# A change to a kernel

A Trainium2 kernel in raw Bass. Each change is traced through the code before it is run; then its result is given, and at the end why.

## The inputs

From the reference program:

~~~python
kernel_name = 'mk_decoder_postln_d1_seqx_r4_7f9eba'
~~~

The reference program's inputs, by name, type and shape:

~~~text
x: float32 [32, 112, 256]
ctx_1024: float32 [32, 375, 256]
mask_BxSxS2_ff0: float32 [32, 112, 375]
L0_attn_norm1_w: float32 [256]
L0_attn_in_proj_w: float32 [1064, 256]
L0_attn_conv_w: float32 [544, 1, 4]
L0_attn_conv_b: float32 [544]
L0_attn_A_param: float32 [8, 16]
L0_attn_dt_bias: float32 [8]
L0_attn_D_skip: float32 [8]
L0_attn_out_proj_w: float32 [256, 512]
L0_attn_out_proj_b: float32 [256]
L0_attn_norm2_w: float32 [256]
L0_attn_fc1_w: float32 [1024, 256]
L0_attn_fc1_b: float32 [1024]
L0_attn_fc2_w: float32 [256, 1024]
L0_attn_fc2_b: float32 [256]
L0_xattn_ln_g: float32 [256]
L0_xattn_ln_b: float32 [256]
L0_xattn_cln_g: float32 [256]
L0_xattn_cln_b: float32 [256]
L0_xattn_Wq: float32 [256, 1024]
L0_xattn_Wkv: float32 [256, 128]
L0_xattn_Wout: float32 [1024, 256]
L0_xattn_W1: float32 [256, 2048]
L0_xattn_W2: float32 [1024, 256]
L0_ffn_w1: float32 [1024, 256]
L0_ffn_b1: float32 [1024]
L0_ffn_w2: float32 [256, 1024]
L0_ffn_b2: float32 [256]
~~~

## The kernel

This version passes the check below. Parts that the changes do not touch are left out, as marked.

~~~python
from contextlib import ExitStack
import numpy as np
import concourse.bass as bass
from concourse import mybir
FP32 = mybir.dt.float32
INT32 = mybir.dt.int32
FP16 = mybir.dt.float16
FP8 = mybir.dt.float8e4
ALU = mybir.AluOpType
ACT = mybir.ActivationFunctionType
B, S, D = 32, 112, 256
J = 375
GB = 4
NG = B // GB
T = GB * S
KD = D // 128
# ... lines 17 to 25 left out
KH = HID // 128
HA, DH = 16, 64
KA = HA * DH // 128
JT, JP = 3, 125
MAGIC = float(0x5F3759DF)
RMS_EPS, LN_EPS, BC_EPS = 1e-6, 1e-5, 1e-6
XR = 3
LOG1P = [float(c) for c in np.polynomial.chebyshev.Chebyshev.interpolate(
    lambda w: np.log1p(w) / w, 10, domain=[1e-9, 1]).convert(kind=np.polynomial.Polynomial).coef]
class Count:
    def __init__(self, sem, per, first=0, apart=None):
        self.sem, self.per, self.first, self.apart = sem, per, first, apart
    def value(self, i, k):
        return i * self.per + (k + self.first)
def hold(eng, count, i, k=0, apart=None):
    v = count.value(i, k)
    if isinstance(v, int) and v <= 0:
        return
    eng.wait_ge(count.sem, v)
    if apart is not None:
        eng.sem_inc(apart, 1)
RSQRT = 10
# ... lines 48 to 58 left out
LN = 3 * GB + 1 + RSQRT
# ... lines 60 to 65 left out
        self.nc, self.at = nc, at
# ... lines 67 to 71 left out
def mixer(nc, ctx0, PS, ident, i_in, x_dram, xm_dram, bc_roots, w):
# ... lines 73 to 106 left out
    X = sb("m_X", [S, XR, GB, D])
    bo = sb("bo", [S, D])
    bf2 = sb("bf2", [S, D])
    xs = sb("m_xs", [S, GB, D])
# ... lines 111 to 114 left out
    st = sb("m_st", [S, 80])
    rr = sb("m_rr", [S, 20])
    bn = sb("m_bn", [S, GB, 6])
    mv = sb("m_mv", [S, GB, 2])
# ... lines 119 to 122 left out
    def count(name, per):
        return Count(ctx0.enter_context(nc.semaphore(name)), per)
# ... lines 125 to 193 left out
    def token(i, b):
        return X[:, i % XR, b, :]
    def sync(sp, early_loads):
        def tokens_in(i):
            sp.dma_start(X[:, i % XR, :, :], x_dram[i * GB:(i + 1) * GB, :, :].rearrange("b s d -> s b d")).then_inc(x_in[i % XR].sem, 16)
# ... lines 199 to 201 left out
        def spread_roots(i):
            sp.wait_ge(a_rr.sem, a_rr.value(i, a_rr.per))
# ... lines 204 to 235 left out
    def tensor(pe, column_means):
        def turn_tokens(i):
            pe.wait_ge(a_nv.sem, a_nv.value(i, a_nv.per))
# ... lines 239 to 243 left out
            for k in range(KD):
                for b in range(GB):
                    last = pe.transpose(bank(tokens_at(i) + k)[:, b * S:(b + 1) * S], xs[:, b, k * 128:(k + 1) * 128], ident[0:S, 0:S])
# ... lines 247 to 268 left out
        def squared_sums(i):
            hold(pe, b_yt, i - 1, b_yt.per)
# ... lines 271 to 280 left out
        def turn_u(i):
            pe.wait_ge(a_si.sem, a_si.value(i, a_si.per))
# ... lines 283 to 288 left out
        def scan(i):
            pe.wait_ge(a_uTc.sem, a_uTc.value(i, GB))
            pe.wait_ge(a_Lm.sem, a_Lm.value(i, a_Lm.per))
            pe.wait_ge(a_R.sem, a_R.value(i, a_R.per))
# ... lines 293 to 332 left out
        def turn_mixed(i):
            pe.wait_ge(b_nv.sem, b_nv.value(i, b_nv.per))
            for k in range(KD):
                for b in range(GB):
                    last = pe.transpose(bank(turned_at(i) + k)[:, b * S:(b + 1) * S], xs[:, b, k * 128:(k + 1) * 128], ident[0:S, 0:S])
# ... lines 338 to 351 left out
        def down(i, b0=0, b1=GB):
            if b0 == 0:
                pe.wait_ge(b_yt.sem, b_yt.value(min(i + 1, LAST), b_yt.per))
# ... lines 355 to 416 left out
    def scalar(act):
# ... lines 418 to 422 left out
        def squares_a(i):
# ... lines 424 to 426 left out
            square_sums(i, lambda b: token(i, b), a_sq, st[:, 0:4])
        def scaled_a(i):
            if i == 0:
                act.wait_ge(a_r0.sem, a_r0.per)
            else:
                act.wait_ge(a_rr.sem, a_rr.value(i - 1, a_rr.per))
            hold(act, a_xt, i - 1, 1)
            hold(act, b_xt, i - 2, 1)
            for b in range(GB):
                act.activation(xs[:, b, :], token(i, b), ACT.Copy, scale=rr[:, b:b + 1]).then_inc(a_nv.sem, 1)
# ... lines 437 to 441 left out
        def squares_b(i):
            act.wait_ge(b_x1.sem, b_x1.value(i, 4))
            hold(act, a_sq, min(i + 2, NG - 1), GB)
            square_sums(i, lambda b: x1[:, i % XR, b, :], b_sq, st[:, 4:8])
# ... lines 446 to 451 left out
        def step_relu(i):
            hold(act, a_Lm, i - 1, a_Lm.per)
# ... lines 454 to 462 left out
        def bc_parts(i):
# ... lines 464 to 466 left out
            hold(act, a_si, i - 1, a_si.per)
            tanh_half(i, 0, BCa[:, 0, :], a_cv, 3)
            tanh_half(i, 1, BCa[:, 1, :], a_cv, 6)
            hold(act, a_R, i - 1, a_R.per)
# ... lines 471 to 487 left out
        def heads(i, part):
            if part == 0:
                act.wait_ge(a_L.sem, a_L.value(i, 2))
                hold(act, b_mt, i - 1, b_mt.per)
            for n in range(2 * part, 2 * part + 2):
                c, h = divmod(n, HG)
# ... lines 494 to 535 left out
        act.dma_start(X[:, 0, :, :], x_dram[0:GB, :, :].rearrange("b s d -> s b d")).then_inc(x_in[0].sem, 16)
# ... lines 537 to 565 left out
    def vector(dve, mean_weights, centred):
        def roots(i):
            sums, v, y, t = st[:, 0:8], st[:, 8:28], rr[:, :], st[:, 28:48]
# ... lines 569 to 574 left out
            dve.tensor_scalar(v[:, 16:20], mv[:, :, 1], LN_EPS, None, ALU.add).then_inc(a_rr.sem, 1)
# ... lines 576 to 578 left out
        def roots_last():
            v, y, t = st[:, 8:12], rr[:, GB:2 * GB], st[:, 28:32]
            dve.wait_ge(b_sq.sem, b_sq.value(NG - 1, GB))
            dve.tensor_scalar(v, st[:, 4:8], 1.0 / D, RMS_EPS, ALU.mult, ALU.add).then_inc(b_lr.sem, 1)
            dve.wait_ge(b_lr.sem, 1)
            rsqrt(dve, v, y, t, b_lr, 0, 1)
        def roots_result(i, k):
            v, y, t = st[:, 8:12], rr[:, 16:20], st[:, 28:32]
            dve.wait_ge(b_ln.sem, b_ln.value(i, 2 * GB))
            dve.tensor_scalar(v, mv[:, :, 1], LN_EPS, None, ALU.add).then_inc(b_lr.sem, 1)
            dve.wait_ge(b_lr.sem, b_lr.value(k, 1))
            rsqrt(dve, v, y, t, b_lr, k, 1)
        def roots_first():
            v, y, t = st[:, 8:12], rr[:, 0:4], st[:, 28:32]
            dve.wait_ge(a_sq.sem, a_sq.value(0, GB))
            dve.tensor_scalar(v, st[:, 0:4], 1.0 / D, RMS_EPS, ALU.mult, ALU.add).then_inc(a_r0.sem, 1)
            dve.wait_ge(a_r0.sem, 1)
            rsqrt(dve, v, y, t, a_r0, 0, 1)
        def scaled_b(i):
            hold(dve, a_xt, min(i + 1, NG - 1), 1)
            for b in range(GB):
                dve.tensor_scalar(xs[:, b, :], x1[:, i % XR, b, :], rr[:, GB + b:GB + b + 1], None, ALU.mult).then_inc(b_nv.sem, 1)
# ... lines 601 to 625 left out
        def softplus(i):
            dve.wait_ge(a_abs.sem, a_abs.value(i, 2))
            hold(dve, a_ch, i - 1, a_ch.per)
# ... lines 629 to 652 left out
        def scale_bc(i):
# ... lines 654 to 657 left out
            dve.wait_ge(a_dt.sem, a_dt.value(i, a_dt.per))
# ... lines 659 to 662 left out
        def left(i):
            dve.wait_ge(a_ch.sem, a_ch.value(i, a_ch.per))
            dve.wait_ge(a_dB.sem, a_dB.value(i, 3))
            hold(dve, a_Lm, i - 1, a_Lm.per)
# ... lines 667 to 694 left out
        def mixed_b(i):
            hold(dve, x_out[i % XR], i // XR)
            for c in range(2):
                dve.wait_ge(b_op.sem, b_op.value(i, 2 * c + 2))
                dst = x1[:, i % XR, 2 * c:2 * c + 2, :]
                dve.tensor_tensor(dst, bank(6 + c)[0:S, :].rearrange("p (b d) -> p b d", d=D), X[:, i % XR, 2 * c:2 * c + 2, :], ALU.add).then_inc(b_x1.sem, 1)
                dve.wait_ge(b_x1.sem, b_x1.value(i, 2 * c + 1))
                dve.tensor_tensor(dst, dst, bo[:, :].unsqueeze(1).to_broadcast([S, 2, D]), ALU.add).then_inc(b_x1.sem, 1)
        def result_b(i):
# ... lines 704 to 711 left out
            norm_stats(dve, i, lambda b: x1[:, i % XR, b, :], bn, mv, b_ln, GB, ready=ready)
        def normed_result(i):
            for b in range(GB):
                dst = x1[:, i % XR, b, :]
                dve.tensor_scalar(dst, dst, mv[:, b, 0:1], rr[:, 16 + b:17 + b], ALU.subtract, ALU.mult).then_inc(b_out.sem, 1)
# ... lines 717 to 736 left out
        dve.memset(st[:, 4:8], 1.0).then_inc(s_one.sem, 1)
        dve.memset(mv[:, :, :], 1.0).then_inc(s_one.sem, 1)
# ... lines 739 to 782 left out
        def result_mean():
            for b in range(GB):
                dve.wait_ge(b_ln.sem, b_ln.value(LAST, b + 1))
                dve.bn_aggr(mv[:, b, :], bn[:, b, :]).then_inc(b_ln.sem, 1)
        return scaled_last, results, roots_result, normed_result, result_half, result_mean
    def gpsimd(pool):
        def chain(i):
            F, G = Fb[:, :, :], Gb[:, :, :]
            pool.wait_ge(a_dt.sem, a_dt.value(i, a_dt.per))
# ... lines 792 to 816 left out
        def right(i):
            F = Fb[:, :, :].rearrange("p c (b j l) -> p c b j l", b=GB, l=Q)
            G = Gb[:, :, :].rearrange("p c (b j l) -> p c b j l", b=GB, l=Q)
            pool.wait_ge(a_ch.sem, a_ch.value(i, a_ch.per))
# ... lines 821 to 834 left out
            hold(pool, b_mt, i - 1, b_mt.per)
# ... lines 836 to 854 left out
        def residuals_b(i):
            pool.wait_ge(b_nv.sem, b_nv.value(i, b_nv.per))
            for c in range(2):
                dst = x1[:, i % XR, 2 * c:2 * c + 2, :]
                pool.tensor_tensor(dst, dst, X[:, i % XR, 2 * c:2 * c + 2, :], ALU.add).then_inc(b_r.sem, 1)
# ... lines 860 to 865 left out
        pool.memset(gm[:, 1], 0.0).then_inc(s_zero.sem, 1)
        pool.wait_ge(s_zero.sem, 4)
        pool.wait_ge(s_acol.sem, 2)
        chain(0)
        right(0)
        for i in range(NG):
            if i + 1 < NG:
                chain(i + 1)
                right(i + 1)
            if i + 1 == NG:
                pool.wait_ge(s_w2.sem, 5 * 16)
            residuals_b(i)
    return sync, tensor, scalar, vector, gpsimd
ROWS = 128
NP = HA // 2 * S // ROWS
STEPS = GB * NP
U = 2 * STEPS
SLOT = 4
MISC = (6, 7, 4, 5)
# ... lines 885 to 891 stand in the diff
JW = JC * BLK
AHEAD_BY = 2
RING = NP + AHEAD_BY
V_AT, V_TAKEN = (1, 2), 3
V_BANKS = (2, 3, 4, 5)
UP_BANKS = (0, 2, 3, 4)
# ... lines 898 to 904 stand in the diff
def schedule():
    at = {(p, s): [] for p in range(STEPS) for s in "XY"}
    at[0, "X"] += [("query", 4), ("query", 5)]
    at[1, "X"] += [("query", 6)]
    at[2, "X"] += [("query", 7)]
    at[6, "X"] += [("gate", 0)]
    at[6, "Y"] += [("value", 0)]
    at[7, "X"] += [("gate", 1)]
    at[7, "Y"] += [("value", 1)]
    at[10, "X"] += [("gate", 2)]
    at[11, "X"] += [("value", 2)]
    at[13, "X"] += [("gate", 4)]
    at[13, "Y"] += [("back", 0), ("back", 1), ("value", 3)]
    at[14, "X"] += [("value", 4)]
    at[14, "Y"] += [("gate", 5)]
    at[15, "X"] += [("value", 5)]
    at[16, "X"] += [("gate", 6)]
    at[17, "X"] += [("value", 6)]
    at[17, "Y"] += [("gate", 7)]
    at[18, "X"] += [("value", 7)]
    at[19, "X"] += [("ftoken", 0), ("ftoken", 1)]
# ... lines 926 to 930 left out
    at[25, "X"] += [("token", 0), ("token", 1)]
    at[25, "Y"] += [("down", 0)]
    at[26, "X"] += [("query", 0)]
    at[26, "Y"] += [("down", 1)]
    at[27, "X"] += [("query", 1), ("query", 2)]
    at[27, "Y"] += [("query", 3)]
    for b in range(GB):
        at[(b - 1) % GB * NP + NP - 2, "Y" if b == 3 else "X"].insert(0, ("kv", b))
    return at
def schedule_first(at):
    first = {place: [piece for piece in at[place] if piece[0] not in ("gate", "value")] for place in at}
# ... lines 942 to 952 left out
START = [("token", 0), ("token", 1), ("mlp", 0), ("mlp", 1), ("query", 0), ("mlp", 2), ("query", 1), ("mlp", 3), ("query", 2),
# ... lines 954 to 959 left out
SEAT = {"gate": (3, 3) + (1,) * 6, "value": (2, 2, 2) + (0,) * 5, "out": (1, 0), "kv": (2, 2, 2, 1), "query": (1, 0, 1, 2, 3, 2, 0, 0),
        "back": (2, 3), "ftoken": (2, 3), "token": (2, 3), "down": (0, 0), "up": (0, 1) * 4}
# ... lines 962 to 965 left out
def ordered(it):
    at = AT_FIRST if it == 0 else AT
    return [(p, piece) for p in range(STEPS) for s in "XY" for piece in at[p, s]
            if not (it == 0 and piece in BEHIND) and not (it == NG - 1 and piece in AHEAD)]
WHERE = {it: {piece: p for p, piece in ordered(it)} for it in range(NG)}
def last_on(it, k, before):
# ... lines 972 to 974 left out
    return last_on(it - 1, k, STEPS) if it > 0 else None
class Seats:
    def __init__(self):
        body, opening = ([x for p in range(STEPS) for s in "XY" for x in at[p, s] if x[0] != "out" or x[2] == KA - 1] for at in (AT, AT_FIRST))
        self.start, _ = self.places(STARTED, True)
        self.first, n0 = self.places([("start",) + x for x in STARTED] + [x for x in opening if x not in BEHIND])
        self.body, self.per = self.places(body)
        self.last, _ = self.places([x for x in body if x not in AHEAD])
        self.base = [n0[k] - self.per[k] for k in range(SEATS)]
    def places(self, order, start=False):
        n, at = [0] * SEATS, {}
# ... lines 986 to 990 left out
    def before(self, it, piece):
# ... lines 992 to 996 left out
        if it == NG - 1:
            return k, self.base[k] + (NG - 1) * self.per[k] + self.last[piece]
        return k, it * self.per[k] + (self.base[k] + self.body[piece])
def norm_stats(dve, i, src, bn, mv, done, width, k0=0, ready=lambda b: None):
    for b in range(width):
        ready(b)
        dve.bn_stats(bn[:, b, :], src(b)).then_inc(done.sem, 1)
    for b in range(width):
        dve.wait_ge(done.sem, done.value(i, k0 + b + 1))
        dve.bn_aggr(mv[:, b, :], bn[:, b, :]).then_inc(done.sem, 1)
def norm_root(dve, i, mv, st, done, width, k0=0):
    v, y, t = st[:, 0:width], st[:, width:2 * width], st[:, 2 * width:3 * width]
    dve.wait_ge(done.sem, done.value(i, k0 + 2 * width))
    dve.tensor_scalar(v, mv[:, 0:width, 1], LN_EPS, None, ALU.add).then_inc(done.sem, 1)
    dve.wait_ge(done.sem, done.value(i, k0 + 2 * width + 1))
    rsqrt(dve, v, y, t, done, i, k0 + 2 * width + 1)
def norm_apply(dve, src, dst, mv, st, done, width):
    y = st[:, width:2 * width]
    for b in range(width):
        dve.tensor_scalar(dst(b), src(b), mv[:, b, 0:1], y[:, b:b + 1], ALU.subtract, ALU.mult).then_inc(done.sem, 1)
def attention(nc, ctx0, PS, apart, ident, xm_dram, ctx_dram, ctx_turned, roots_dram, mask_dram, out_dram, w):
    sb = Arena(nc, ARENA_AT)
    cx = sb("x_cx", [JP, JT, D])
    cols = sb("x_cols", [128, 8])
    fb1 = sb("f_b1", [128, KH])
    st = sb("x_st", [128, 64])
    bn = sb("x_bn", [128, 4 * GB, 6])
    mv = sb("x_mv", [128, 4 * GB, 2])
# ... lines 1025 to 1027 left out
    X = sb("X", [S, XB, GB, D])
# ... lines 1029 to 1032 left out
    xs = sb("x_xs", [S, GB, D])
# ... lines 1034 to 1036 left out
    cT = sb("x_cT", [128, KD, J])
    rb = sb("x_rb", [128, J])
# ... lines 1039 to 1053 left out
    so = sb("x_so", [S, GB, D])
    OT.append(sb("x_OT1", [128, GB, KA * S]))
    wo = sb("x_wo", [128, KA, D])
    w2 = sb("x_w2", [128, KH, D])
    fw1 = sb("f_w1", [128, KD, HID])
    assert sb.at <= ARENA_END
    def count(name, per, first=0):
        return Count(ctx0.enter_context(nc.semaphore(name)), per, first, apart)
    ln_g, ln_b, cg, cb = (cols[:, 2 * n:2 * n + 2] for n in range(4))
    fw2 = ff[:, :, 0:D]
    oq = th[0:S, :, :].rearrange("p k t -> p (k t)").bitcast(FP16)[:, 0:GB * D].rearrange("p (b d) -> p b d", d=D)
    l_q = count("x_lq", 0)
    l_kv = count("x_lkv", 0)
    l_x = [count(f"x_lx{n}", 16) for n in range(XB)]
    l_w1 = count("x_lw1", 0)
    l_w2 = count("x_lw2", 0)
    l_up = count("f_lup", 0)
    l_down = count("f_ldown", 0)
    s_half = count("x_half", 0)
    s_q = count("f_q", 0)
    l_cx = count("x_lcx", 16 * GB)
    l_ct = count("x_lct", 16 * GB)
    l_va = [count(f"x_lva{n}", VPARTS * 16 * GB // 2) for n in range(2)]
    c_t = count("c_t", GB)
    l_rs = count("x_lrs", 16 * GB)
    l_rb = count("x_lrb", 16 * GB)
    w_col = count("w_col", 0)
    w_mean = count("w_mean", 0)
    w_done = count("w_done", 0)
    l_mk = [count(f"x_lmk{n}", 16 * STEPS // SLOT) for n in range(SLOT)]
# ... lines 1084 to 1092 stand in the diff
    h_e = count("h_e", U)
    h_r = count("h_r", STEPS)
    h_n = count("h_n", U)
    h_t = count("h_t", U)
    h_o = count("h_o", GB)
# ... lines 1098 to 1106 stand in the diff
    t_bk = count("t_bk", 1)
    t_so = count("t_so", 1)
    t_ln = count("t_ln", HLN)
    t_ft = count("t_ft", 1)
    t_fx = count("t_fx", 1)
    t_up = count("t_up", KH)
    t_hq = count("t_hq", KH)
    t_dn = count("t_dn", 1)
    t_s = count("t_s", 1)
    t_fl = count("t_fl", HLN)
    t_out = count("t_out", 16)
    def bank(n):
        return PS[:, n, :]
    def token(ap, i, b):
        return ap[:, i % XB, b, :]
    def vacant(eng, it, piece):
        k, n = seats.before(it, piece)
        if n > 0:
            eng.wait_ge(free[k].sem, n)
        if k >= 2:
            b, r = divmod(WHERE[it][piece], NP)
# ... lines 1128 to 1130 left out
    def filled(eng, it, piece):
        k, n = seats.before(it, piece)
        eng.wait_ge(full[k].sem, n + 1)
        return bank(MISC[k]), free[k].sem
# ... lines 1135 to 1137 left out
    def back(i, p, n):
        return (i, p - n) if p >= n else (i - 1, p - n + STEPS)
    def tile_of(p):
        b, n = divmod(p, NP)
        return (n + NP - AHEAD_BY * (b % 2)) % NP
    def place_of(p):
        return tile_of(p) + AHEAD_BY * (p // NP % 2)
# ... lines 1145 to 1152 left out
    def held_by(it, b):
        return it + 1 if b == 0 else it
# ... lines 1155 to 1171 left out
        for k in range(KD):
            dve.scalar_tensor_tensor(out=wkv[:, k, :], in0=wkv[:, k, :], scalar=cg[:, k:k + 1], in1=bank(4)[:, 0:2 * DH],
                                     op0=ALU.mult, op1=ALU.subtract).then_inc(w_done.sem, 1)
        dve.tensor_copy(kvb[:, :], bank(4)[:, 2 * DH:2 * DH + 1]).then_inc(w_done.sem, 1)
    def sync(sp, mlp):
        def masks(i, p):
            b, r = p // NP, tile_of(p)
            hold(sp, h_m, i, 2 * (p - SLOT) + 2)
            src = mask_dram[i * GB + b, Q * r:Q * r + ROWS, :]
            sp.dma_start(mk[:, p % SLOT, :], src).then_inc(l_mk[p % SLOT].sem, 16)
        def contexts(i, b):
            sp.dma_start(cx[:, :, :], ctx_dram[i * GB + b, :, :].rearrange("(p t) d -> p t d", p=JP)).then_inc(l_cx.sem, 16)
        def turned_in(i, b):
            sp.dma_start(cT[:, :, :], ctx_turned[i * GB + b, :, :].rearrange("(k p) j -> p k j", p=128)).then_inc(l_ct.sem, 16)
        def values(i, b):
            sp.wait_ge(c_t.sem, c_t.value(i, b + 1))
            hold(sp, h_o, i, b - 1)
            for a in range(RB):
                for k in range(DH // BLK):
# ... lines 1191 to 1200 stand in the diff
        def group(it, first=False, last=False):
            for p in range(STEPS):
                if p == 15 and not first and not last:
                    sp.wait_ge(o_s.sem, o_s.value(it, 0))
                    tokens_in(it + 1)
                if p == 6 and it >= 2:
                    result(it - 2)
                if p + 3 < STEPS:
                    masks(it, p + 3)
                elif not last:
                    masks(it + 1, p + 3 - STEPS)
                if first and p == 3:
                    tokens_out(LAST - 1)
                if first and p == MLP_NORM + 2:
                    tokens_out(LAST)
                if first and p == MLP_NORM + 4:
                    for i in range(NG - XR, NG):
                        stored(i)
                    for dst, src in ((w2[:, :, :], w["x_w2"]), (wo[:, :, :], w["x_wo"])):
                        sp.dma_start(dst, src).then_inc(l_w2.sem, 16)
                    for dst, src in ((fw1[:, :, :], w["f_w1"]), (fb1[:, :], w["f_b1"])):
                        sp.dma_start(dst, src).then_inc(l_up.sem, 16)
                b, r = divmod(p, NP)
                if last and b == GB - 1:
                    continue
                n, g = (b + 1) % GB, it + (b + 1) // GB
                if r == 1:
                    filled(sp, made_in(it, b), ("kv", b))
                    turned_in(g, n)
                if r == 2:
                    roots_out(g, n)
                    if g + (n + 1) // GB < NG:
                        contexts(g + (n + 1) // GB, (n + 1) % GB)
                if r == 3:
                    roots_in(g, n)
                if r == NP - 1:
                    values(g, n)
# ... lines 1238 to 1244 stand in the diff
        tokens_in(0)
        contexts(0, 0)
        scanned()
        sp.dma_start(wq[:, :, :], w["x_wq"]).then_inc(l_q.sem, 16)
        turned_in(0, 0)
        for p in range(3):
            masks(0, p)
        for dst, src in ((fw2[:, :, :], w["f_w2"]), (fb2[:, :], w["f_b2"])):
            sp.dma_start(dst, src).then_inc(l_down.sem, 16)
        stored(1)
        tokens_in(1)
        mixed()
        sp.dma_start(w1[:, :, :], w["x_w1"]).then_inc(l_w1.sem, 16)
        roots_out(0, 0)
        contexts(0, 1)
        roots_in(0, 0)
        tokens_out(LAST - 2)
        values(0, 0)
        group(0, first=True)
        for it in range(1, NG - 1):
            group(it)
        group(NG - 1, last=True)
        for h in range(2):
            b0 = (NG - 1) * GB + GH * h
            sp.wait_ge(t_fl.sem, t_fl.value(h, HLN))
            sp.dma_start(out_dram[b0:b0 + GH, :, :].rearrange("b s d -> s b d"), xs[:, pair_of(h), :]).then_inc(t_out.sem, 16)
# ... lines 1271 to 1278 stand in the diff
            for n in range(2) if p == 0 else (p + 1,) if p < NP else ():
                emptied(pe, i - 1 if n < QUERIES or i == 0 else i, ("query", n))
            if p % NP == 0:
                emptied(pe, made_in(i, b), ("kv", b))
            hold(pe, h_m, i, 2 * p)
            for e in range(2):
                rows = slice(DH * e, DH * e + DH)
                pe.matmul(bank(e)[:, 0:J], qT[rows, b, r * ROWS:(r + 1) * ROWS], kT[rows, b % 2, :], start=True, stop=True).then_inc(h_s.sem, 1)
        def times_v(i, b, part):
            if part == 0:
                it, p = (i, (b + 1) * NP + V_AT[0]) if b < GB - 1 else (i + 1, V_AT[0])
                for k in (2, 3) if it < NG else ():
                    user = last_on(it, k, p)
                    if user is not None:
                        emptied(pe, *user)
                pe.wait_ge(l_va[b % 2].sem, l_va[b % 2].value(i, VPARTS * 16 * (b // 2 + 1)))
                pe.wait_ge(h_t.sem, h_t.value(i, 2 * NP * (b + 1)))
                hold(pe, o_c, i, RB * b)
            places = slice(AHEAD_BY * (b % 2), AHEAD_BY * (b % 2) + NP)
            for c in range(JC // len(V_AT) * part, JC // len(V_AT) * (part + 1)):
                for a in range(RB):
                    rows = slice(BLK * a, BLK * a + BLK)
                    for e in range(2):
                        last = pe.matmul(bank(V_BANKS[a])[DH * e:DH * e + DH, 0:NP * BLK], va[rows, b % 2, c, :], blocks[rows, places, e, c, :],
# ... lines 1303 to 1305 left out
        def out_part(it, c, n):
# ... lines 1307 to 1312 left out
            for m in range(2 * n, 2 * n + 2):
                k, at = m % KA, slice(c * 128, (c + 1) * 128)
                lhs, rhs = (w2[:, k, at], ff[:, k, :]) if m < KH else (wo[:, k, at], OT[(it - 1) % 2][:, :, k * S:(k + 1) * S])
# ... lines 1316 to 1325 left out
        def tokens(it, piece, src):
            to, done = vacant(pe, it, piece)
            k = piece[-1]
            for b in range(GB):
                last = pe.transpose(to[:, b * S:(b + 1) * S], src[:, b, k * 128:(k + 1) * 128], ident[0:S, 0:S])
            last.then_inc(done, 1)
        def part(it, piece):
            kind, n = piece[0], piece[-1]
            if kind == "out":
                out_part(it, piece[1], n)
            elif kind == "back":
                if n == 0:
                    for c in range(KD):
                        emptied(pe, it, ("out", c, KA - 1))
                to, done = vacant(pe, it, piece)
                for b in (2 * n, 2 * n + 1):
                    for c in range(KD):
                        at = (b % 2) * D + c * 128
                        last = pe.transpose(to[0:S, at:at + 128], oT[:, c, b * S:(b + 1) * S], ident[:, :])
# ... lines 1345 to 1351 stand in the diff
                    for k in range(KD):
                        emptied(pe, it, ("token", k))
                up_tile(it, piece, wq, n * 128, xn)
            elif kind == "gate":
                up_tile(it, piece, w1, HID + n * 128, xn)
            elif kind == "value":
# ... lines 1358 to 1364 stand in the diff
                    for k in range(KD):
                        emptied(pe, it, ("ftoken", k))
                up_tile(it, piece, fw1, n * 128, fxn)
            elif kind == "down":
                if n == 0:
                    for m in (KH - 2, KH - 1):
                        emptied(pe, it, ("up", m))
                to, done = vacant(pe, it, piece)
                for b in range(2):
                    at = (2 * n + b) * S
                    for k in range(KH):
# ... lines 1376 to 1382 stand in the diff
                last.then_inc(done, 1)
        def group(it, first=False, last=False):
            for p in range(STEPS):
                scores(it, p)
                if first and p == MLP_SUM[1] + 1:
                    result_taken(LAST)
                parts(it, p, "X", first, last)
                if p % NP in V_AT and (p >= NP or not first):
                    i, at = back(it, p, NP)
                    times_v(i, at // NP, V_AT.index(p % NP))
                parts(it, p, "Y", first, last)
                if first and p in MLP_DOWN:
                    if p == MLP_DOWN[0]:
                        result_taken(LAST - 1)
                    down_token(MLP_DOWN.index(p))
                if last and p >= STEPS - 3:
                    early(p)
        def end_out(h, c, k0, k1):
            if h == 0 and c == 0 and k0 == 0:
# ... lines 1402 to 1410 left out
            for m in range(k0, k1):
                k, at = m % KA, slice(c * 128, (c + 1) * 128)
                lhs, rhs = (w2[:, k, at], half(ff[:, k, :], h)) if m < KH else (wo[:, k, at], OT[(NG - 1) % 2][:, pair_of(h), k * S:(k + 1) * S])
# ... lines 1414 to 1427 left out
        def end_turn(h):
            to = bank(6)
            pe.wait_ge(t_ln.sem, t_ln.value(h, HLN))
            for k in range(KD):
                for b in range(GH):
                    at = k * TH + b * S
                    last = pe.transpose(to[:, at:at + S], xs[:, GH * h + b, k * 128:(k + 1) * 128], ident[0:S, 0:S])
# ... lines 1435 to 1455 left out
        def early(p):
            if p == STEPS - 3:
                end_out(0, 0, 0, KH + KA)
            elif p == STEPS - 2:
# ... lines 1460 to 1463 left out
        def parts(it, p, slot, first, last):
            if first and p == W1_AT and slot == "X":
# ... lines 1466 to 1477 left out
        group(0, first=True)
        pe.wait_ge(l_w2.sem, 2 * 16)
        pe.wait_ge(s_half.sem, 1)
        pe.wait_ge(l_up.sem, 2 * 16)
        pe.wait_ge(s_q.sem, 2)
        for it in range(1, NG - 1):
# ... lines 1484 to 1499 left out
    def scalar(act, mlp):
# ... lines 1501 to 1510 left out
        def heads_out(i, b):
            if b == 0 and i >= 2:
                filled(act, i - 1, ("out", KD - 1, KA - 1))
            act.wait_ge(h_o.sem, h_o.value(i, b + 1))
            for a in range(RB):
                act.activation(OT[i % 2][:, b, :].rearrange("p (r a x) -> p r a x", a=RB, x=BLK)[:, :, a, :],
                               bank(V_BANKS[a])[:, 0:NP * BLK].rearrange("p (r x) -> p r x", x=BLK), ACT.Copy).then_inc(o_c.sem, 1)
        def part(it, piece):
            kind, n = piece[0], piece[-1]
            if kind == "token":
                src, done = filled(act, it, piece)
# ... lines 1522 to 1524 left out
            elif kind == "query":
                src, done = filled(act, it, piece)
# ... lines 1527 to 1529 left out
            elif kind == "gate":
                src, _ = filled(act, it, piece)
                if n == 0:
                    hold(act, f_s, it - 1, 0)
# ... lines 1534 to 1536 left out
            elif kind == "ftoken":
                src, done = filled(act, it, piece)
                act.activation(fxn[:, n, :], src[:, 0:T], ACT.Copy).then_inc(done, 1)
            elif kind == "up":
                src, done = filled(act, it, piece)
                if n == 0 and it > 1:
                    filled(act, it - 1, ("down", 1))
                act.activation(hq[:, n, :], src[:, 0:T], ACT.Relu, bias=fb1[:, n:n + 1], saturate=False).then_inc(done, 1)
            elif kind == "kv":
                src, done = filled(act, it, piece)
                hold(act, h_s, held_by(it, n), 2 * NP * (n - 1))
                act.activation(kT[0:DH, n % 2, :], src[0:DH, 0:J], ACT.Identity, bias=kvb[0:DH, :])
                act.wait_ge(c_v.sem, c_v.value(held_by(it, n), n + 1))
                act.activation(kT[DH:2 * DH, n % 2, :], src[0:DH, 0:J], ACT.Identity, bias=kvb[0:DH, :]).then_inc(done, 1)
            elif kind == "out" and n == KA - 1:
                src, done = filled(act, it, piece)
                if piece[1] == 0 and it > 1:
                    filled(act, it - 1, ("back", 1))
# ... lines 1555 to 1559 left out
        def group(it, first=False, last=False):
            for p in range(STEPS):
# ... lines 1562 to 1564 left out
                if p % NP == V_TAKEN and (p >= NP or not first):
                    i, at = back(it, p, NP)
                    heads_out(i, at // NP)
                parts(it, p, "X", first, last)
                parts(it, p, "Y", first, last)
                if last and p >= STEPS - 2:
                    end_out(0, p - (STEPS - 2))
        def end_out(h, c):
            if h == 0 and c == 0:
                filled(act, NG - 1, ("back", 1))
# ... lines 1575 to 1579 left out
        def end_up(h, n0, n1):
            for n in range(n0, n1):
                if h == 0 and n == 0:
                    filled(act, NG - 1, ("down", 1))
# ... lines 1584 to 1592 left out
        group(0, first=True)
        act.wait_ge(l_up.sem, 2 * 16)
        for it in range(1, NG - 1):
            group(it)
        group(NG - 1, last=True)
        scaled(NG - 1, STEPS - 1)
# ... lines 1599 to 1606 left out
    def vector(dve, mlp):
        x_bn, c_bn, o_bn, f_bn = (bn[:, GB * n:GB * n + GB, :] for n in range(4))
        x_mv, c_mv, o_mv, f_mv = (mv[:, GB * n:GB * n + GB, :] for n in range(4))
        x_st, c_st, o_st, f_st = (st[:, 16 * n:16 * n + 12] for n in range(4))
        def highest(i, p):
            k = 2 * (p % SLOT)
            dve.wait_ge(l_mk[p % SLOT].sem, l_mk[p % SLOT].value(i, 16 * (p // SLOT + 1)))
            for e in range(2):
                u = 2 * p + e
                dve.wait_ge(h_s.sem, h_s.value(i, u + 1))
                hold(dve, h_t, i, u + 1 - 2 * SLOT)
                dve.tensor_tensor_reduce(pr[:, k + e, 0:J], bank(e)[:, 0:J], mk[:, p % SLOT, :], -1.0, 3.0e38, ALU.add, ALU.min,
                                         mx[:, k + e:k + e + 1]).then_inc(h_m.sem, 1)
        def divide(i, p):
            k = 2 * (p % SLOT)
            dve.wait_ge(h_e.sem, h_e.value(i, 2 * p + 2))
            dve.reciprocal(rc[:, k:k + 2], sums[:, k:k + 2]).then_inc(h_r.sem, 1)
        def turn(i, p):
            if p % NP == AHEAD_BY:
                hold(dve, h_o, i, p // NP)
            for e in range(2):
                dve.wait_ge(h_n.sem, h_n.value(i, 2 * p + e + 1))
                dve.transpose(blocks[:, place_of(p), e, :, :].rearrange("p c x -> p (c x)"), pr[:, 2 * (p % SLOT) + e, :]).then_inc(h_t.sem, 1)
        def context_norm(it, b, stage):
# ... lines 1631 to 1644 stand in the diff
                dve.wait_ge(l_x[i % XB].sem, l_x[i % XB].value(i // XB + 1, 0))
                norm_stats(dve, i, lambda b: token(X, i, b), x_bn[0:S], x_mv[0:S], x_ln, GB)
# ... lines 1647 to 1670 stand in the diff
                dve.wait_ge(x_th.sem, x_th.value(it, n + 1))
                src, done = filled(dve, it, piece)
                if n == 0 and it >= 1:
                    dve.wait_ge(o_ff.sem, o_ff.value(it, 0))
                dve.scalar_tensor_tensor(out=ff[:, n, :], in0=th[:, n % 2, :], scalar=1.0, in1=src[:, 0:T], op0=ALU.add, op1=ALU.mult).then_inc(done, 1)
            elif kind == "value":
                src, done = filled(dve, it, piece)
                emptied(dve, it, ("gate", n))
                dve.tensor_tensor(ff[:, n, :], ff[:, n, :], src[:, 0:T], ALU.mult).then_inc(done, 1)
            elif kind == "kv":
                src, _ = filled(dve, it, piece)
                dve.tensor_scalar(vT[DH:2 * DH, 0:J], src[DH:2 * DH, 0:J], kvb[DH:2 * DH, :], None, ALU.add).then_inc(c_v.sem, 1)
                dve.wait_ge(c_v.sem, c_v.value(held_by(it, n), n + 1))
                last = n - 1 if n > 0 else GB - 1
                if held_by(it, n) > 0 or n > 0:
                    at = held_by(it, n) if n > 0 else held_by(it, n) - 1
                    dve.wait_ge(l_va[last % 2].sem, l_va[last % 2].value(at, VPARTS * 16 * (last // 2 + 1)))
                dve.transpose(vT[0:DH, :], vT[DH:2 * DH, :]).then_inc(c_t.sem, 1)
            elif kind == "back":
                i = it - 1
                src, done = filled(dve, it, piece)
                if n == 0:
                    hold(dve, f_out, i)
                dve.tensor_tensor(so[:, 2 * n:2 * n + 2, :], src[0:S, :].rearrange("p (b d) -> p b d", d=D), X[:, i % XB, 2 * n:2 * n + 2, :], ALU.add).then_inc(done, 1)
                emptied(dve, it, piece)
                dve.sem_inc(o_s.sem, 1)
            elif kind == "down":
                i = it - 1
                src, done = filled(dve, it, piece)
                o = oq[:, 2 * n:2 * n + 2, :]
                dve.tensor_tensor(o, src[0:S, :].rearrange("p (b d) -> p b d", d=D), fb2q[:, :].unsqueeze(1).to_broadcast([S, 2, D]), ALU.add).then_inc(done, 1)
                emptied(dve, it, piece)
                dve.tensor_tensor(so[:, 2 * n:2 * n + 2, :], o, so[:, 2 * n:2 * n + 2, :], ALU.add).then_inc(f_s.sem, 1)
        def end_back(h):
            dve.wait_ge(t_bk.sem, t_bk.value(h, 1))
            dve.tensor_tensor(xs[:, pair_of(h), :], bank(6)[0:S, :].rearrange("p (b d) -> p b d", d=D), X[:, (NG - 1) % XB, pair_of(h), :], ALU.add).then_inc(t_so.sem, 1)
            dve.wait_ge(t_so.sem, t_so.value(h, 1))
        def end_norm(h, stage):
            bn_h, mv_h, st_h = o_bn[0:S, pair_of(h), :], o_mv[0:S, pair_of(h), :], o_st[0:S, 6 * h:6 * h + 6]
            if stage == 0:
                norm_stats(dve, h, lambda b: xs[:, GH * h + b, :], bn_h, mv_h, t_ln, GH)
            elif stage == 1:
                norm_root(dve, h, mv_h, st_h, t_ln, GH)
            else:
# ... lines 1715 to 1720 stand in the diff
            dve.tensor_tensor(xs[:, pair_of(h), :], o, xs[:, pair_of(h), :], ALU.add).then_inc(t_s.sem, 1)
            dve.wait_ge(t_s.sem, t_s.value(2 * h, 2))
            bn_h, mv_h, st_h = f_bn[0:S, pair_of(h), :], f_mv[0:S, pair_of(h), :], f_st[0:S, 6 * h:6 * h + 6]
            norm_stats(dve, h, lambda b: xs[:, GH * h + b, :], bn_h, mv_h, t_fl, GH)
            norm_root(dve, h, mv_h, st_h, t_fl, GH)
            norm_apply(dve, lambda b: xs[:, GH * h + b, :], lambda b: xs[:, GH * h + b, :], mv_h, st_h, t_fl, GH)
        def parts(it, p, slot, first, last):
            for piece in (AT_FIRST if first else AT)[p, slot]:
                if not (first and piece in BEHIND) and not (last and piece in AHEAD):
                    part(it, piece)
        def group(it, first=False, last=False):
            for p in range(STEPS):
                highest(it, p)
# ... lines 1734 to 1743 stand in the diff
                if first and p == MLP_SUM[1]:
                    result_mean()
                if first and p == MLP_ROOT:
                    roots_result(LAST, 3)
                if first and p == MLP_NORM:
                    normed_result(LAST)
                if first and p == 5:
                    dve.wait_ge(l_down.sem, 2 * 16)
                    dve.tensor_copy(fw2q[:, :, :], fw2, saturate=False).then_inc(s_q.sem, 1)
                    dve.tensor_copy(fb2q[:, :], fb2[:, :]).then_inc(s_q.sem, 1)
# ... lines 1754 to 1760 stand in the diff
                for stage in (FINAL_LAST if last else FINAL).get(p, ()) if not first else ():
                    final_norm(it - 1, stage)
                divide(it, p)
        dve.memset(vT[DH:2 * DH, J:JW], 0.0)
        dve.memset(pr[:, :, J:JW], 0.0)
        dve.sem_inc(f_s.sem, f_s.first)
        dve.sem_inc(f_out.sem, f_out.first)
        scaled_last, results, roots_result, normed_result, result_half, result_mean = mlp
        tokens_norm(-1, 0)
        tokens_norm(-1, 1)
        scaled_last()
        tokens_norm(-1, 2)
# ... lines 1773 to 1779 stand in the diff
        context_norm(0, 1, 0)
        group(0, first=True)
        for it in range(1, NG - 1):
            group(it)
        group(NG - 1, last=True)
        turn(NG - 1, STEPS - 1)
        end_back(0)
        end_norm(0, 0)
        end_norm(0, 1)
        end_norm(0, 2)
        end_back(1)
        for stage in range(3):
            end_norm(1, stage)
        end_down(0)
        end_down(1)
    return sync, tensor, scalar, vector, gpsimd, early_loads, column_means, mean_weights, centred
def program(nc, x, ctx_dram, ctx_turned, mask_dram, w, out):
    xm = nc.dram_tensor("x_mixed", (B, S, D), FP32, kind="Internal").ap()
    bc_roots = nc.dram_tensor("bc_roots", (S, 2 * GB), FP32, kind="Internal").ap()
    roots = nc.dram_tensor("context_roots", (JP, JT), FP32, kind="Internal").ap()
# ... lines 1800 to 1887 left out
~~~

## The check

Each version is built for the chip and then run in the instruction-level simulator with its race detector on. The run must end, and the outputs must be finite and agree with the reference within bounds. A version can fail by a data race, a semaphore race, a deadlock, NaN or inf, wrong values, a read of memory that it has not written, or a refusal by the build. The simulator fills memory that was never written with NaN and refuses most reads of bytes that still belong to an earlier tile.

## Change 1, to the kernel above

~~~diff
--- before.py
+++ after.py
@@ -885,7 +885,7 @@
 SEATS = len(MISC)
 XB = 2
 RESULT, TOKENS, TOKENS_FIRST = (16, 17, 18), (20, 23, 24), (16, 17, 20)
-FINAL, FINAL_NEXT, FINAL_LAST = {STEPS - 1: (0,)}, {2: (1,), 4: (2,)}, {STEPS - 2: (0,), STEPS - 1: (1, 2)}
+FINAL, FINAL_NEXT, FINAL_LAST, FINAL_AT = {STEPS - 1: (0,)}, {2: (1,)}, {STEPS - 2: (0,), STEPS - 1: (1,)}, 4
 BLK = 32
 RB = ROWS // BLK
 JC = 12
@@ -898,7 +898,6 @@
 CONTEXT = (0, 1, 4)
 VPARTS = RB * DH // BLK
 CROOT = 2 * JT + 1 + RSQRT
-CLN = CROOT + KD
 GH = GB // 2
 TH = GH * S
 HLN = 3 * GH + 1 + RSQRT
@@ -1084,9 +1083,11 @@
     full = [count(f"x_full{n}", 0) for n in range(SEATS)]
     free = [count(f"x_free{n}", 0) for n in range(SEATS)]
     seats = Seats()
-    x_ln = count("x_ln", LN)
+    x_ln = count("x_ln", LN - GB)
+    x_nm = count("x_nm", GB)
     x_th = count("x_th", KH)
-    c_ln = count("c_ln", GB * CLN)
+    c_ln = count("c_ln", GB * CROOT)
+    c_nm = count("c_nm", GB * KD)
     c_v = count("c_v", GB)
     h_s = count("h_s", U)
     h_m = count("h_m", U)
@@ -1098,9 +1099,11 @@
     o_c = count("o_c", RB * GB)
     o_s = count("o_s", 2)
     o_ff = count("o_ff", 1)
-    o_ln = count("o_ln", LN)
+    o_ln = count("o_ln", LN - GB)
+    o_nm = count("o_nm", GB)
     f_s = count("f_s", 2, 1)
-    f_ln = count("f_ln", LN)
+    f_ln = count("f_ln", LN - GB)
+    f_nm = count("f_nm", GB)
     f_out = count("f_out", 16, 1)
     t_o = count("t_o", KD)
     t_oT = count("t_oT", KD)
@@ -1191,10 +1194,11 @@
                     sp.dma_start(va[BLK * a:BLK * a + BLK, b % 2, :, BLK * k:BLK * k + BLK],
                                  vT[BLK * k:BLK * k + BLK, :].rearrange("p (c x) -> p c x", x=BLK)).then_inc(l_va[b % 2].sem, 16)
         def roots_out(i, b):
-            sp.wait_ge(c_ln.sem, c_ln.value(i, CLN * b + CROOT))
+            sp.wait_ge(c_ln.sem, c_ln.value(i, CROOT * (b + 1)))
             sp.dma_start(roots_dram[:, :], st[0:JP, 16 + JT:16 + 2 * JT]).then_inc(l_rs.sem, 16)
         def roots_in(i, b):
             sp.wait_ge(l_rs.sem, l_rs.value(i, 16 * (b + 1)))
+            hold(sp, c_nm, i, KD * b)
             sp.dma_start(rb[:, :], roots_dram[:, :].rearrange("p t -> (p t)").unsqueeze(0).to_broadcast([128, J])).then_inc(l_rb.sem, 16)
         def tokens_in(i):
             sp.dma_start(X[:, i % XB, :, :], xm_dram[i * GB:(i + 1) * GB, :, :].rearrange("b s d -> s b d")).then_inc(l_x[i % XB].sem, 16)
@@ -1238,7 +1242,7 @@
             if last:
                 result(it - 1)
         def result(i):
-            sp.wait_ge(f_ln.sem, f_ln.value(i, LN))
+            sp.wait_ge(f_nm.sem, f_nm.value(i, GB))
             sp.dma_start(out_dram[i * GB:(i + 1) * GB, :, :].rearrange("b s d -> s b d"), so[:, :, :]).then_inc(f_out.sem, 16)
         tokens_out, stored, scanned, mixed = mlp
         stored(0)
@@ -1271,8 +1275,42 @@
         sp.wait_ge(f_out.sem, f_out.value(NG - 1, 0))
         sp.wait_ge(t_out.sem, t_out.value(2, 0))
     def gpsimd(pool):
-        pool.wait_ge(l_w2.sem, 2 * 16)
-        pool.tensor_scalar(w2[:, :, :], w2[:, :, :], 0.5, None, ALU.mult).then_inc(s_half.sem, 1)
+        x_mv, o_mv, f_mv = (mv[0:S, GB * n:GB * n + GB, :] for n in (0, 2, 3))
+        x_st, o_st, f_st = (st[0:S, 16 * n:16 * n + 12] for n in (0, 2, 3))
+        def context_scaled(it, b):
+            i = held_by(it, b)
+            pool.wait_ge(l_ct.sem, l_ct.value(i, 16 * (b + 1)))
+            pool.wait_ge(l_rb.sem, l_rb.value(i, 16 * (b + 1)))
+            for k in range(KD):
+                pool.tensor_tensor(cT[:, k, :], cT[:, k, :], rb[:, :], ALU.mult).then_inc(c_nm.sem, 1)
+        def tokens_normed(it):
+            i = it + 1
+            pool.wait_ge(x_ln.sem, x_ln.value(i, x_ln.per))
+            filled(pool, it - 1, ("token", 1))
+            norm_apply(pool, lambda b: token(X, i, b), lambda b: xs[:, b, :], x_mv, x_st, x_nm, GB)
+        def result_normed(i):
+            pool.wait_ge(o_ln.sem, o_ln.value(i, o_ln.per))
+            norm_apply(pool, lambda b: so[:, b, :], lambda b: so[:, b, :], o_mv, o_st, o_nm, GB)
+        def final_normed(i):
+            pool.wait_ge(f_ln.sem, f_ln.value(i, f_ln.per))
+            norm_apply(pool, lambda b: so[:, b, :], lambda b: so[:, b, :], f_mv, f_st, f_nm, GB)
+        context_scaled(-1, 0)
+        for it in range(NG):
+            first, last = it == 0, it == NG - 1
+            for p in range(STEPS):
+                b, r = divmod(p, NP)
+                if r == CONTEXT[2] and not (last and b == GB - 1):
+                    context_scaled(it, (b + 1) % GB)
+                if p == FINAL_AT and it >= 2:
+                    final_normed(it - 2)
+                if p == RESULT[2] and not first:
+                    result_normed(it - 1)
+                if p == (TOKENS_FIRST if first else TOKENS)[2] and not last:
+                    tokens_normed(it)
+                if first and p == STEPS - 1:
+                    pool.wait_ge(l_w2.sem, 2 * 16)
+                    pool.tensor_scalar(w2[:, :, :], w2[:, :, :], 0.5, None, ALU.mult).then_inc(s_half.sem, 1)
+        final_normed(NG - 2)
     def tensor(pe, mlp):
         def scores(i, p):
             b, r = p // NP, tile_of(p)
@@ -1345,7 +1383,7 @@
                 last.then_inc(done, 1)
             elif kind == "token":
                 if n == 0:
-                    pe.wait_ge(x_ln.sem, x_ln.value(it + 1, LN))
+                    pe.wait_ge(x_nm.sem, x_nm.value(it + 1, GB))
                 tokens(it, piece, xs)
             elif kind == "query":
                 if n == 0:
@@ -1358,7 +1396,7 @@
                 up_tile(it, piece, w1, n * 128, xn)
             elif kind == "ftoken":
                 if n == 0:
-                    pe.wait_ge(o_ln.sem, o_ln.value(it - 1, LN))
+                    pe.wait_ge(o_nm.sem, o_nm.value(it - 1, GB))
                 tokens(it, piece, so)
             elif kind == "up":
                 if n == 0:
@@ -1376,7 +1414,7 @@
                         last = pe.matmul(to[0:S, b * D:(b + 1) * D], hq[:, k, at:at + S], fw2q[:, k, :], start=(k == 0), stop=(k == KH - 1))
                 last.then_inc(done, 1)
             elif kind == "kv":
-                pe.wait_ge(c_ln.sem, c_ln.value(held_by(it, n), CLN * (n + 1)))
+                pe.wait_ge(c_nm.sem, c_nm.value(held_by(it, n), KD * (n + 1)))
                 to, done = vacant(pe, it, piece)
                 for k in range(KD):
                     last = pe.matmul(to[:, 0:J], wkv[:, k, :], cT[:, k, :], start=(k == 0), stop=(k == KD - 1))
@@ -1631,14 +1669,9 @@
             i = held_by(it, b)
             if stage == 0:
                 dve.wait_ge(l_cx.sem, l_cx.value(i, 16 * (b + 1)))
-                norm_stats(dve, i, lambda t: cx[:, t, :], c_bn[0:JP], c_mv[0:JP], c_ln, JT, CLN * b)
+                norm_stats(dve, i, lambda t: cx[:, t, :], c_bn[0:JP], c_mv[0:JP], c_ln, JT, CROOT * b)
             elif stage == 1:
-                norm_root(dve, i, c_mv[0:JP], c_st[0:JP], c_ln, JT, CLN * b)
-            else:
-                dve.wait_ge(l_ct.sem, l_ct.value(i, 16 * (b + 1)))
-                dve.wait_ge(l_rb.sem, l_rb.value(i, 16 * (b + 1)))
-                for k in range(KD):
-                    dve.tensor_tensor(cT[:, k, :], cT[:, k, :], rb[:, :], ALU.mult).then_inc(c_ln.sem, 1)
+                norm_root(dve, i, c_mv[0:JP], c_st[0:JP], c_ln, JT, CROOT * b)
         def tokens_norm(it, stage):
             i = it + 1
             if stage == 0:
@@ -1647,24 +1680,17 @@
             elif stage == 1:
                 norm_root(dve, i, x_mv[0:S], x_st[0:S], x_ln, GB)
             else:
-                if it >= 0:
-                    filled(dve, it - 1, ("token", 1))
-                norm_apply(dve, lambda b: token(X, i, b), lambda b: xs[:, b, :], x_mv[0:S], x_st[0:S], x_ln, GB)
+                norm_apply(dve, lambda b: token(X, i, b), lambda b: xs[:, b, :], x_mv[0:S], x_st[0:S], x_nm, GB)
         def result_norm(i, stage):
             if stage == 0:
                 norm_stats(dve, i, lambda b: so[:, b, :], o_bn[0:S], o_mv[0:S], o_ln, GB, ready=lambda b: dve.wait_ge(o_s.sem, o_s.value(i, b // 2 + 1)))
             elif stage == 1:
                 norm_root(dve, i, o_mv[0:S], o_st[0:S], o_ln, GB)
-            else:
-                hold(dve, f_s, i, 0)
-                norm_apply(dve, lambda b: so[:, b, :], lambda b: so[:, b, :], o_mv[0:S], o_st[0:S], o_ln, GB)
         def final_norm(i, stage):
             if stage == 0:
                 norm_stats(dve, i, lambda b: so[:, b, :], f_bn[0:S], f_mv[0:S], f_ln, GB, ready=lambda b: dve.wait_ge(f_s.sem, f_s.value(i, b // 2 + 1)))
             elif stage == 1:
                 norm_root(dve, i, f_mv[0:S], f_st[0:S], f_ln, GB)
-            else:
-                norm_apply(dve, lambda b: so[:, b, :], lambda b: so[:, b, :], f_mv[0:S], f_st[0:S], f_ln, GB)
         def part(it, piece):
             kind, n = piece[0], piece[-1]
             if kind == "gate":
@@ -1715,6 +1741,8 @@
                 norm_apply(dve, lambda b: xs[:, GH * h + b, :], lambda b: xs[:, GH * h + b, :], mv_h, st_h, t_ln, GH)
         def end_down(h):
             dve.wait_ge(t_dn.sem, t_dn.value(h, 1))
+            if h == 0:
+                dve.wait_ge(f_nm.sem, f_nm.value(NG - 2, GB))
             o = oq[:, pair_of(h), :]
             dve.tensor_tensor(o, bank((7, 1)[h])[0:S, :].rearrange("p (b d) -> p b d", d=D), fb2q[:, :].unsqueeze(1).to_broadcast([S, GH, D]), ALU.add).then_inc(t_s.sem, 1)
             dve.wait_ge(t_s.sem, t_s.value(2 * h, 1))
@@ -1734,10 +1762,10 @@
                 if p >= 1 or not first:
                     turn(*back(it, p, 1))
                 b, r = divmod(p, NP)
-                if r in CONTEXT and not (last and b == GB - 1) and not (first and p == 0):
+                if r in CONTEXT[:2] and not (last and b == GB - 1) and not (first and p == 0):
                     context_norm(it, (b + 1) % GB, CONTEXT.index(r))
                 at = TOKENS_FIRST if first else TOKENS
-                if p in at and not last:
+                if p in at[:2] and not last:
                     tokens_norm(it, at.index(p))
                 if first and p in MLP_SUM:
                     result_half(MLP_SUM.index(p))
@@ -1754,7 +1782,7 @@
                     dve.wait_ge(s_q.sem, 2)
                 parts(it, p, "X", first, last)
                 parts(it, p, "Y", first, last)
-                if not first and p in RESULT:
+                if not first and p in RESULT[:2]:
                     result_norm(it - 1, RESULT.index(p))
                 for stage in FINAL_NEXT.get(p, ()) if it >= 2 else ():
                     final_norm(it - 2, stage)
@@ -1773,7 +1801,6 @@
         for stage in range(2):
             context_norm(-1, 0, stage)
         results()
-        context_norm(-1, 0, 2)
         roots_result(LAST - 1, 2)
         normed_result(LAST - 1)
         part(-1, ("kv", 0))
~~~

### Trace

1. Hunks, in order.
- `FINAL_NEXT`, `FINAL_LAST` lose stage 2; `FINAL_AT = 4` is new.
- `CLN` goes.
- `x_ln`, `o_ln`, `f_ln` shrink to `LN - GB`, and `c_ln` to `GB * CROOT`; `x_nm`, `o_nm`, `f_nm` (per GB) and `c_nm` (per GB*KD) are new.
- `roots_out` waits at `CROOT * (b + 1)`; `roots_in` gains a hold on `c_nm`.
- `result` waits on `f_nm`.
- `gpsimd` takes the scaling of `cT` and three `norm_apply` jobs on `xs` and `so`; the halving of `w2` moves to the end of the first group.
- PE waits for token, ftoken and kv move to the `_nm` counts.
- DVE loses stage 2 of the four norms, with its waits on `l_ct`, `l_rb`, `token` and `f_s`; `tokens_norm(-1, 2)` stays, counting on `x_nm`.
- `end_down(0)` waits on `f_nm`.
- The DVE loops take `[:2]`, and the opening drops `context_norm(-1, 0, 2)`.

2. Counts. RSQRT = 10, so LN = 3*4+1+10 = 23 and LN-GB = 19. `norm_stats` gives 8, the add gives 1, `rsqrt` gives 10: 19. CROOT = 6+1+10 = 17 for JT = 3, and each context produces 17. `norm_apply` gives 4 and context scaling 2. The totals agree.

3. Slices and legality. Pool's `st[0:S, 16 * n:16 * n + 12]` for n = 0, 2, 3 matches `x_st, o_st, f_st`; `norm_apply` takes columns 4:8, the y of `norm_root`. The `mv` rows match too. All operands are SBUF, so the PSUM ban on GpSimd is not met; `filled(pool, ...)` only waits. In-place `so` and the scalars stay in one partition, and their producers are on DVE behind a semaphore. The `cT` products touch different k.

4. Does Pool see complete inputs? `x_ln.value(i, x_ln.per)`, and likewise `o_ln` and `f_ln`, is reached only by the last `rsqrt` increment. `context_scaled` waits for both `l_ct` and `l_rb`. For b = 3 it takes (b+1)%4 = 0, and `held_by` gives it+1, equal to SP's `g`. For the opening, `held_by(-1, 0)` = 0.

5. `rb`: DVE formerly waited. SP for (0,1) now holds `c_nm` at 2, the two products of (0,0); for (1,0) it holds 8. That closes the overwrite. `cT` is reloaded only after `filled(sp, ..., ("kv", b))`, whose matmul follows `c_nm`.

6. Removed DVE wait on `l_rb`: can `norm_root` for context b+1 overwrite y, st columns 19:22, while `roots_out` still reads it, or `roots_out` overwrite `roots_dram` during the earlier `roots_in`? NP = 7, so stages 0 and 1 run at r = 0 and 1, and kv at r = 5 of the block before. DVE's kv part does `filled`; PE's kv follows `c_nm`, which follows Pool's `l_rb` wait, which follows `l_rs`. DVE therefore reaches the next stage 1 after both DMAs. In the opening `part(-1, ("kv", 0))` precedes `context_norm(0, 1, 0)`. The chain holds transitively.

7. `xs`: Pool for it = 0 waits `filled(pool, -1, ("token", 1))`, so the first transposes have read DVE's `xs`. `x_nm` is raised by two engines: DVE to 4, then Pool to 8. Pool's first increment comes after PE passed the wait at 4, so no wait can be met by the wrong increment.

8. `x_mv` and `x_st`: DVE rewrites them at p = 20 and p = 23 of the next group. Before that, DVE's gate 0 at p = 6 waits on a matmul using `xn`, which follows the tokens, which follow `x_nm` full. `X[i % 2]` is reloaded only after `o_s.value(it, 0)`, well past Pool's read two groups earlier.

9. `so`: back writes after `hold(dve, f_out, i)`. Stats end in `o_ln` 19, Pool normalises at p = 18, and PE's ftoken at p = 19 waits `o_nm`. DVE's down adds to `so` only after `filled` of down, behind up and ftoken. The removed `hold(dve, f_s, i, 0)` asked for 2i+1, the previous group's downs; for i >= 1 those precede `f_ln`, then `f_nm`, the store and `f_out` that back already waited for, and for i = 0 the threshold is the initial increment.

10. `f_mv` and `f_st`: the next stage 0 at p = 27 comes after back at p = 13, which waits for `f_out`, hence `f_nm`. In the last group stages are at 26 and 27, Pool runs `final_normed(NG - 2)` after its loop, and `end_down(0)` waits for it before touching `f_mv`. `end_norm` reuses `o_mv` after DVE consumed the last down, which follows Pool's p = 18 work.

11. Deadlock? Pool order in a middle group: p = 4 context 1, then final(it-2); 11 context 2; 18 context 3, then result; 24 tokens; 25 context 0. SP supplies roots at 3, 10, 17, 24; DVE supplies the final root at 2, result root at 17, tokens root at 23. SP's `result(it - 2)` at 6 needs Pool's 4; DVE's back at 13 needs that store. PE consumes kv at 5, 12, 19, 26, ftoken at 19 and token at 25. Each need points to an earlier place. Could Pool's `l_w2` wait block? SP loads `w2` at MLP_NORM+4 in the first group; Pool's work up to p = 25 does not need it, and PE's `s_half` wait follows group 0.

12. Mixer boundary. Pool runs attention after `residuals_b(NG - 1)`, which needs `b_nv` of the last group; `scaled_last()` on DVE precedes `results()`. No cycle shows.

13. Opening kv: PE's wait formerly implied that DVE's `results()` had ended, which no longer follows. Could kv 0 write a bank `results()` still reads? At the start its seat is 0, bank 6, which token 0 also used; `vacant` waits for that seat. The banks read in `results()` and part of `START` are left out, so no conflict can be shown from the print.

14. Halved `w2` is written after `l_w2` and read by PE after `s_half`; nothing changes except its place in Pool's queue. Added storage is none, and four semaphores are added; the existing total is not printed in full.

15. Weighing: every removed wait that could be tested is replaced by a chain through `_nm`, `full`, or `f_out`. The riskiest new access is Pool's in-place write of `so` beside DVE and PE, closed by `pe.wait_ge(o_nm.sem, o_nm.value(it - 1, GB))` and by `f_nm` before the store. The lost order around `results()` is the remaining doubt; a data race there would be the likeliest failure. The forecast is a pass.

Verdict before the run: it passes the check (chance of passing: 75 in 100).

### Result

The version passed the check. It also gave the right result on a Trainium2 chip.

## Why change 1 passed

A near version failed with a data race:

~~~text
RaceCondition: Single-core race (core 0)
WRITE(x_mv_100) without proper synchronization with prior op READ(x_mv_100) which is Pool instruction #715, but this WRITE is only synchronized with Pool instructions through #714.
[cut]
~~~

From that version to this one:

~~~diff
--- before.py
+++ after.py
@@ -1742,4 +1742,6 @@
         def end_down(h):
             dve.wait_ge(t_dn.sem, t_dn.value(h, 1))
+            if h == 0:
+                dve.wait_ge(f_nm.sem, f_nm.value(NG - 2, GB))
             o = oq[:, pair_of(h), :]
             dve.tensor_tensor(o, bank((7, 1)[h])[0:S, :].rearrange("p (b d) -> p b d", d=D), fb2q[:, :].unsqueeze(1).to_broadcast([S, GH, D]), ALU.add).then_inc(t_s.sem, 1)
~~~

The likeliest break was in the shared statistics buffer. `final_normed` on Pool reads `f_mv` and `f_st` as scalars after DVE writes them. In groups it = 2 and later, DVE's next overwrite, at place 27 (26 in the last group), comes after its back piece has passed `hold(dve, f_out, i)`; that store waited for `f_nm`.

The tail has no such back piece. Pool runs `final_normed(NG - 2)` after its loop, while DVE proceeds to `end_down(0)`, whose `norm_stats` rewrites `f_mv` for the last group. The lines that raise `t_dn` are left out; by its use it reports the PE's down matmul, and the message shows that it does not order DVE behind Pool's last products.

The line that closes it is `dve.wait_ge(f_nm.sem, f_nm.value(NG - 2, GB))`, reached only when all four Pool products of group NG - 2 are complete. The near version differs only in lacking it. Its message names a WRITE of `x_mv_100`, the `mv` buffer, against a READ by Pool #715. Likely that is the first product of `final_normed(NG - 2)`, with DVE ordered only through the earlier `result_normed` work up to #714.

The rule comes from the message: a write must be ordered behind the reading instruction itself. The rest comes from the code. The chip gave the right result for this version; the near version on a chip is not run.

The trace in hindsight. The forecast was right. Step 10 decided it: it placed `final_normed(NG - 2)` after Pool's loop and found the `end_down(0)` wait before `f_mv` is touched, the very line the near version lacks. Step 15 ranked Pool's in-place `so` as riskiest; the near version failed on `mv` instead. Recounted: 8 + 1 + 10 = 19, 6 + 1 + 10 = 17, products 4 and 2, and places 4, 11, 18, 24, 25 all hold. Step 13 left open whether kv 0 could meet `results()` now that PE no longer waits for it; that and step 12's mixer boundary rested on left-out lines. For the simulator, the pass settles both: no race and no deadlock was found.

To carry over. When a normalisation's last stage moves from DVE to another engine, check each rewrite of the shared statistics, the tail after the loop included, for a wait on the new engine's completion count; the store that orders it in the loop may not stand in the tail.
